# A change to a kernel

A Trainium2 kernel in raw Bass. Each change is traced through the code before it is run; then its result is given, and at the end why.

## The inputs

From the reference program:

~~~python
kernel_name = 'mk_flamingo_gated_d4_seqx_r4_73cd3e'
~~~

The reference program's inputs, by name, type and shape:

~~~text
x: float32 [16, 128, 256]
ctx_1024: float32 [16, 128, 256]
mask_BxSxS2_ik1: int32 [16, 128, 128]
g_xattn: float32 [4]
g_ffn: float32 [4]
L0_ffn_norm1_w: float32 [256]
L0_ffn_Wq: float32 [256, 256]
L0_ffn_Wk: float32 [256, 64]
L0_ffn_Wv: float32 [256, 64]
L0_ffn_Wo: float32 [256, 256]
L0_ffn_norm2_w: float32 [256]
L0_ffn_router_w: float32 [256, 8]
L0_ffn_router_b: float32 [8]
L0_ffn_W1: float32 [8, 256, 1024]
L0_ffn_b1: float32 [8, 1024]
L0_ffn_W2: float32 [8, 256, 1024]
L0_ffn_b2: float32 [8, 1024]
L0_ffn_W3: float32 [8, 1024, 256]
L0_ffn_b3: float32 [8, 256]
L1_xattn_Wq: float32 [256, 256]
L1_xattn_bq: float32 [256]
L1_xattn_Wk: float32 [256, 256]
L1_xattn_bk: float32 [256]
L1_xattn_Wv: float32 [256, 256]
L1_xattn_bv: float32 [256]
L1_xattn_Wo: float32 [256, 256]
L1_xattn_bo: float32 [256]
L1_ffn_sg_w: float32 [512, 256]
L1_ffn_su_w: float32 [512, 256]
L1_ffn_sd_w: float32 [256, 512]
L1_ffn_router_w: float32 [8, 256]
L1_ffn_routing_bias: float32 [8]
L1_ffn_wg: float32 [8, 512, 256]
L1_ffn_wu: float32 [8, 512, 256]
L1_ffn_wd: float32 [8, 256, 512]
L2_xattn_w_sim: float32 [768]
L2_xattn_b_sim: float32 [1]
L2_xattn_W_qv: float32 [1024, 256]
L2_xattn_b_qv: float32 [256]
L2_ffn_clip_x: float32 [1]
L2_ffn_clip_down: float32 [1]
L2_ffn_w_gate: float32 [704, 256]
L2_ffn_w_up: float32 [704, 256]
L2_ffn_w_down: float32 [256, 704]
L3_xattn_gamma: float32 [256]
L3_xattn_beta: float32 [256]
L3_ffn_Wg: float32 [4, 256]
L3_ffn_bg: float32 [4]
L3_ffn_Wi: float32 [1024, 256]
L3_ffn_Wo: float32 [256, 1024]
L3_ffn_A: float32 [4, 4, 256]
L3_ffn_B: float32 [4, 1024, 4]
~~~

## The kernel

This version passes the check below. Parts that the changes do not touch are left out, as marked.

~~~python
from contextlib import ExitStack
import numpy as np
import concourse.bass as bass
from concourse import mybir
ALU = mybir.AluOpType
ACT = mybir.ActivationFunctionType
AX = mybir.AxisListType.X
F32 = mybir.dt.float32
BF16 = mybir.dt.bfloat16
F32R = mybir.dt.float32r
I32 = mybir.dt.int32
U32 = mybir.dt.uint32
B, S, D = 16, 128, 256
P = 128
KD = D // P
T = B * S
# ... lines 17 to 23 left out
BANK = 512
NB = 8
ROUND = 12582912.0
SLOTS = 256
ROUTED = (2 * T + 8 * (SLOTS - 1)) // SLOTS
C_IDENT, C_DECAY, C_COS, C_SIN, C_CAUSAL, C_LESS, C_HEAD, C_IOTA, C_END = (
# ... lines 30 to 48 left out
    def __init__(self, eng, sem):
        self.eng, self.sem, self.n = eng, sem, 0
    def step(self, ins):
        ins.then_inc(self.sem, 1)
        self.n += 1
    def wait(self):
        self.eng.wait_ge(self.sem, self.n)
def build(nc, I, out):
    top = ExitStack()
    names = {}
    layer_sems = []
    def sb_in(ctx, name, shape, dt=F32):
        return ctx.enter_context(nc.sbuf_tensor(name, shape, dt))
    def sem(name):
        names[name] = names.get(name, 0) + 1
        assert names[name] == 1, name
        handle = nc.alloc_semaphore(name=name)
        layer_sems.append(handle)
        return handle
# ... lines 68 to 71 left out
    with top:
        X = sb_in(top, "X", [P, B, D])
        Z = sb_in(top, "Z", [P, B, D])
        CONST = sb_in(top, "CONST", [P, C_END])
        IDB = sb_in(top, "IDB", [P, P], BF16)
        GATES = sb_in(top, "GATES", [P, 8])
        STATS = sb_in(top, "STATS", [P, B, 6])
        MV = sb_in(top, "MV", [P, B, 2])
# ... lines 80 to 87 stand in the diff
            names["ZT"] = names.get("ZT", 0) + 1
            ZT = sb_in(ctx, f"ZT{names['ZT']}", [P, KD, T])
# ... lines 90 to 97 stand in the diff
        def stats(b, src):
            return nc.vector.bn_stats(STATS[:, b, :], src[:, b, :])
# ... lines 100 to 106 stand in the diff
                def _(sp):
                    for n in range(PARTS):
                        sp.dma_start(X[:, part(n), :], I["x"][part(n)].rearrange("b s d -> s b d")).then_inc(s_x[n], 16)
                    sp.dma_start(CONST[:, :], I["consts"]).then_inc(s_const, 16)
                    for i, g in enumerate(("g_xattn", "g_ffn")):
# ... lines 112 to 124 stand in the diff
                    nc.scalar.activation(GATES[:, :], GATES[:, :], ACT.Tanh).then_inc(s_gate, 1)
                @block.vector
                def _(dve):
                    for n in range(PARTS):
                        dve.wait_ge(s_x[n], 16)
                        for b in range(B)[part(n)]:
                            stats(b, X).then_inc(s_xs, 1)
# ... lines 132 to 155 left out
                def _(sp):
                    for dst, array in loads:
                        sp.dma_start(dst, array).then_inc(s_ld, 16)
                    if loads:
                        sp.wait_ge(s_ld, 16 * len(loads))
                @block.tensor
                def _(pe):
                    if turned:
                        for i in range(HB):
                            pe.wait_ge(s_zd, i + 1)
                            pe.wait_ge(s_za, i + 1)
                            turn_pair(i, Z, IDENT).then_inc(s_tr, 1)
# ... lines 168 to 251 left out
                def _(sp):
                    for tile, array in loads:
                        sp.dma_start(tile, array).then_inc(s_ld, 16)
                    if loads:
                        sp.wait_ge(s_ld, 16 * len(loads))
                @block.tensor
                def _(pe):
                    for i in range(pairs):
                        turn_pair(i, src, ident).then_inc(s_tr, 1)
                @block.vector
                def _(dve):
                    for i in range(0, pairs, 2):
                        dve.wait_ge(s_tr, i + 1)
                        nc.vector.tensor_copy(pair_target(dst, i), pair_bank(i, src.dtype)).then_inc(s_even, 1)
                @block.scalar
                def _(act):
                    for i in range(1, pairs, 2):
                        act.wait_ge(s_tr, i + 1)
                        nc.scalar.copy(pair_target(dst, i), pair_bank(i, src.dtype)).then_inc(s_odd, 1)
        def project(tag, W, sources, jobs_of, ones=None, loads=(), combine=None):
# ... lines 272 to 274 left out
            s_full, s_dve, s_act, s_one, s_ld = (
                sem(f"{tag}_{n}") for n in ("full", "emptied_dve", "emptied_act", "ones", "loaded"))
            emptied = lambda j: sum(jobs[i][1][4] == jobs[j][1][4] for i in range(j + 1))
            with nc.Block() as block:
                @block.sync
# ... lines 280 to 285 stand in the diff
                        pe.wait_ge(s_ld, 16 * len(loads))
                    for j, (n, (src, at, cols, r, eng, _)) in enumerate(jobs):
                        if j >= NB:
                            pe.wait_ge(s_dve if jobs[j - NB][1][4] == "dve" else s_act, emptied(j - NB))
# ... lines 290 to 310 left out
                def _(act):
                    run = empties(act, "act", s_act)
                    for n in range(BLOCKS):
                        run(n)
                @block.vector
                def _(dve):
# ... lines 317 to 323 left out
                    if combine is not None:
                        combine.end(dve)
                @block.gpsimd
# ... lines 327 to 334 stand in the diff
                if bias is None:
# ... lines 336 to 353 left out
                    def _(act):
                        act.wait_ge(s_ctx, 16)
                        for j in range(B // 2):
                            nc.scalar.activation(SQ[:, 2 * j:2 * j + 2, :], CTX[:, 2 * j:2 * j + 2, :],
                                                 ACT.Square).then_inc(s_sq, 1)
                    @block.tensor
                    def _(pe):
                        for j in range(B // 2):
                            pe.wait_ge(s_sq, j + 1)
                            nc.tensor.matmul(PS[:, j, :], CONST[:, C_DECAY:C_DECAY + P], SQ[:, 2 * j:2 * j + 2, :],
                                             start=True, stop=True).then_inc(s_r, 1)
# ... lines 365 to 382 left out
                    def _(pool):
                        for j in range(B // 2):
                            two = slice(2 * j, 2 * j + 2)
                            pool.wait_ge(s_t, j + 1)
                            nc.gpsimd.tensor_tensor(X[:, two, :], X[:, two, :], R[:, two, :], ALU.add).then_inc(s_x, 1)
# ... lines 388 to 511 left out
        def l0_attention():
            layernorm("l0a_ln", rms=True, have_stats=True)
            with ExitStack() as c:
                new_zt(c)
                AO = sb_in(c, "l0a_AO", [P, B, D])
                with ExitStack() as c2:
# ... lines 518 to 520 left out
                    with ExitStack() as c3:
                        W = sb_in(c3, "l0a_W", [P, KD, 2 * D + NG * DH])
                        XR = AO
                        with ExitStack() as c4:
# ... lines 525 to 527 left out
                            CS = sb_in(c4, "l0a_CS", [P, 4, P])
# ... lines 529 to 531 left out
                            with nc.Block() as block:
                                @block.sync
                                def _(sp):
                                    sp.dma_start(N1[:, :], I["norm1_rows"]).then_inc(s_n, 16)
                                    at = 0
                                    for w, n in (("L0_ffn_Wq", D), ("wk_rep", D), ("L0_ffn_Wv", NG * DH)):
                                        sp.dma_start(W[:, :, at:at + n],
                                                     I[w].rearrange("(k p) n -> p k n", p=P)).then_inc(s_w, 16)
# ... lines 540 to 546 stand in the diff
                                                         .rearrange("p b (i two) -> p b two i", two=2)[:, :, par, :])
                                table = lambda n: (CS[:, n, :].rearrange("p (o i) -> p o i", o=1)
# ... lines 549 to 596 left out
                                def _(pe):
                                    for i in range(B // 2):
                                        pe.wait_ge(s_xr, 2 * (i // (B // 4) + 1))
                                        turn_pair(i, XR, IDENT).then_inc(s_tr, 1)
# ... lines 601 to 630 left out
                def _(dve):
                    for j in range(B):
                        dve.wait_ge(s_full, j + 1)
                        empty(j, PS[:, j % NB, :]).then_inc(s_empty, 1)
                @block.scalar
                def _(act):
                    for j in range(B):
                        act.wait_ge(s_empty, j + 1)
                        if j >= 2:
                            act.wait_ge(s_then, j - 1)
                        then(j).then_inc(s_then, 1)
# ... lines 642 to 690 left out
                def _(pool):
                    pool.wait_ge(s_gb, 1)
                    for b in range(B):
                        nc.gpsimd.tensor_tensor(X[:, b, :], X[:, b, :], BIAS, ALU.add).then_inc(s_xb, 1)
# ... lines 695 to 709 left out
        def top_two(s_chain_name, c, dve, SRC, M8, IX, IXF, OH, experts):
# ... lines 711 to 718 left out
            iota = CONST[:, C_IOTA:C_IOTA + experts].rearrange("p (o e) -> p o e", o=1).broadcast_to([P, B, experts])
            for k in range(2):
                c.step(nc.vector.tensor_tensor(
# ... lines 722 to 728 stand in the diff
                M8 = sb_in(c, f"{tag}_M8", [P, B, 8])
                IX = sb_in(c, f"{tag}_IX", [P, B, 8], U32)
# ... lines 731 to 737 left out
                G = sb_in(c, f"{tag}_G", [P, 3, B])
                SL = sb_in(c, f"{tag}_SL", [P, 2, B, E8])
# ... lines 740 to 747 stand in the diff
                with nc.Block() as block:
                    @block.tensor
                    def _(pe):
# ... lines 751 to 754 left out
                        ins.then_inc(s_log, 1)
                        pe.wait_ge(s_sel, 1)
# ... lines 757 to 767 stand in the diff
                        if gating == "softmax":
# ... lines 769 to 774 stand in the diff
                        dve.wait_ge(s_log, 1)
# ... lines 776 to 854 left out
# ... lines 855 to 870 stand in the diff
# ... lines 871 to 874 left out
                self.s_up = [sem(f"{tag}_up_loaded{par}") for par in range(2)]
                self.s_down = [sem(f"{tag}_down_loaded{par}") for par in range(2)]
# ... lines 877 to 888 left out
            def first_tiles(self, sp):
                for j in range(2):
                    e = self.expert(sp, 0, j)
                    self.up(sp, e, j)
# ... lines 893 to 899 stand in the diff
            R = SLOTS // P
            RING = 4
            tiles = ROUTED
# ... lines 903 to 906 left out
            with ExitStack() as c:
# ... lines 908 to 912 left out
                CH = sb_in(c, f"{tag}_CH", [P, 2, KD, SLOTS], F32R)
                CL = sb_in(c, f"{tag}_CL", [P, 2, KD, SLOTS], F32R)
                SG = sb_in(c, f"{tag}_SG", [P, RING, SLOTS])
                HR = sb_in(c, f"{tag}_HR", [P, RING, SLOTS])
# ... lines 917 to 922 stand in the diff
                s_bias, s_row, s_store = ([sem(f"{tag}_{n}{par}") for par in range(2)]
                                          for n in ("down_bias", "rows_loaded", "stored"))
                (s_uh, s_ul, s_dh, s_dl, s_turn, s_ch, s_cl, s_up_done, s_silu, s_hr, s_hh, s_hl, s_y,
                 s_ycopy) = (sem(f"{tag}_{n}") for n in (
# ... lines 927 to 929 left out
# ... lines 930 to 937 stand in the diff
# ... lines 938 to 946 left out
                exists = lambda i, j: not isinstance(i, int) or 2 * i + j < tiles
                count = lambda i, j, f: NF * (2 * i + j) + f
                chunk_begun = lambda i, j, f, n: not isinstance(i, int) or count(i, j, f) >= n
                with nc.Block() as block:
# ... lines 951 to 961 stand in the diff
                                weights.up(sp, e, j)
# ... lines 963 to 970 left out
                        def down_bias(i, j):
                            e = weights.expert(sp, i, j)
                            if begun(i, j, 2):
                                sp.wait_ge(s_ycopy, 2 * i + j - 1)
# ... lines 975 to 977 left out
                        if bias:
                            down_bias(*LAST)
# ... lines 980 to 986 stand in the diff
                                for r in range(R):
                                    ins = nc.tensor.transpose(tb(j)[:, (k * R + r) * P:(k * R + r + 1) * P],
                                                              ROW[:, j % 2, r, k * P:(k + 1) * P], IDENT)
                            ins.then_inc(s_turn, 1)
# ... lines 991 to 1035 left out
                    def _(act):
# ... lines 1037 to 1065 left out
                            nc.scalar.copy(HH[:, j % 2, f, :], HR[:, f % RING, :]).then_inc(s_hh, 1)
# ... lines 1067 to 1076 stand in the diff
                                if chunk_begun(i, j, f, NF - 2):
                                    down_high(i, j - 1, f + 2)
                                if chunk_begun(i, j, f, 1):
                                    hidden_high(i, j, f - 1)
# ... lines 1081 to 1088 stand in the diff
                        turns(act, tile)
# ... lines 1090 to 1099 stand in the diff
                            j, f = j + f // NF, f % NF
                            if exists(i, j):
# ... lines 1102 to 1121 left out
                        def hidden_low(i, j, f):
                            j, f = j + f // NF, f % NF
                            dve.wait_ge(s_hh, count(i, j, f) + 1)
                            nc.vector.tensor_tensor(HL[:, j % 2, f, :], HR[:, f % RING, :],
                                                    HH[:, j % 2, f, :].bitcast(F32), ALU.subtract).then_inc(s_hl, 1)
                        def cols_low(i, j):
                            dve.wait_ge(s_ch, 2 * i + j + 1)
                            nc.vector.tensor_tensor(CL[:, j % 2, :, :], cols_v(tb(j)), CH[:, j % 2, :, :].bitcast(F32),
                                                    ALU.subtract).then_inc(s_cl, 1)
# ... lines 1131 to 1137 stand in the diff
                                ins = nc.vector.tensor_tensor(
                                    Y[:, j % 2, :, :], src,
# ... lines 1140 to 1142 left out
                            ins.then_inc(s_ycopy, 1)
# ... lines 1144 to 1158 left out
                        out_rows(*BEFORE_LAST)
# ... lines 1160 to 1196 stand in the diff
                        self.x_stats(dve, b - 1)
            def end(self, dve):
                self.x_stats(dve, B - 1)
# ... lines 1200 to 1206 stand in the diff
                                        (I["l0_b12"], I["l0_b3_rows"]))
                with ExitStack() as c2:
                    new_zt(c2)
                    XN = sb_in(c2, "l0m_XN", [P, B, D])
# ... lines 1211 to 1215 left out
                    with nc.Block() as block:
# ... lines 1217 to 1231 left out
                        def _(pe):
                            for i in range(B // 2):
                                pe.wait_ge(s_n, 2 * i + 2)
                                turn_pair(i, XN, IDENT).then_inc(s_tr, 1)
                        @block.vector
                        def _(dve):
# ... lines 1238 to 1243 left out
                            for b in range(B):
# ... lines 1245 to 1271 stand in the diff
                with ExitStack() as c1:
                    weights = ExpertWeights(c1, "l1m_e", 512, I["l1_up"], I["l1_down"], TE, None)
                    with ExitStack() as c2:
                        RW = sb_in(c2, "l1m_RW", [P, KD, 8])
                        RB = sb_in(c2, "l1m_RB", [P, 8])
                        SU = sb_in(c2, "l1m_SU", [P, KD, 2, 512])
                        SD = sb_in(c2, "l1m_SD", [P, 4, D])
                        layernorm("l1m_ln", have_stats=True, turned=True, loads=[
# ... lines 1280 to 1298 stand in the diff
                BLOCKS = (hi - lo) // R
                with ExitStack() as c:
                    CH = sb_in(c, f"{tag}_CH", [P, 2, KD, TOK], F32R)
                    CL = sb_in(c, f"{tag}_CL", [P, 2, KD, TOK], F32R)
# ... lines 1303 to 1305 left out
                    HL = sb_in(c, f"{tag}_HL", [P, 2, NF, TOK], F32R)
# ... lines 1307 to 1314 left out
                    with nc.Block() as block:
                        @block.sync
# ... lines 1317 to 1326 stand in the diff
                                for r in range(R):
# ... lines 1328 to 1440 left out
        def rows_softmax(tag, QT, extra_col, E, NMAX, mask=None, scale=1.0):
            with ExitStack() as c:
                RS = sb_in(c, f"{tag}_RS", [P, 2, B])
                LG = sb_in(c, f"{tag}_LG", [P, 4, S]) if mask else None
# ... lines 1445 to 1489 left out
                    def _(act):
                        for b in range(B):
                            act.wait_ge(s_max, b + 1)
                            src = LG[:, b % 4, :] if mask else PS[:, b % 4, 0:S]
                            nc.scalar.activation(E[:, b, :], src, ACT.Exp, bias=NMAX[:, b:b + 1],
                                                 accum_out=RS[:, 0, b:b + 1]).then_inc(s_exp, 1)
# ... lines 1496 to 1499 left out
                def _(pe):
                    for b in range(B):
                        ins = nc.tensor.transpose(PS[:, b // 4, (b % 4) * S:(b % 4 + 1) * S], E[:, b, :], IDENT)
                        if b % 4 == 3:
                            ins.then_inc(s_tr, 1)
# ... lines 1505 to 1509 left out
                def _(dve):
                    copies(dve, 0, nc.vector.tensor_copy)
                @block.scalar
                def _(act):
                    copies(act, 1, nc.scalar.copy)
# ... lines 1515 to 1569 left out
                    def _(sp):
                        for tile, array in ((WC[:, :, :], I["l2_wsim_cols"]), (W1[:, :, :, :], I["l2_w1_columns"]),
                                            (BS[:, :], I["l2_bsim_rows"]), (BQ[:, :], I["l2_bqv_rows"]),
                                            (WQ[:, :, :], I["L2_xattn_W_qv"].rearrange("(k p) n -> p k n", p=P))):
                            sp.dma_start(tile, array).then_inc(s_ld, 16)
# ... lines 1575 to 1841 left out
                def _(act):
                    for n, (src, ix) in enumerate(parts):
                        if n >= 2:
                            act.wait_ge(s_q, n - 1)
                        nc.scalar.activation(tmp(n, src), src, ACT.Identity, scale=inv_of(ix),
                                             bias=RND[0:src.shape[0], 0:1]).then_inc(s_r, 1)
# ... lines 1848 to 1859 left out
                def _(pool):
                    nc.gpsimd.partition_all_reduce(OUT[:, 2:3], PM, P, bass.bass_isa.ReduceOp.max).then_inc(s_ar, 1)
# ... lines 1862 to 1869 left out
        def l2_ffn():
# ... lines 1871 to 1873 left out
            with ExitStack() as c:
                CL = sb_in(c, "l2f_CL", [P, 2])
# ... lines 1876 to 1899 left out
                        def _(pool):
                            nc.gpsimd.memset(ONES[:, :], 1.0).then_inc(s_one, 1)
                            nc.gpsimd.memset(RND[:, :], ROUND).then_inc(s_one, 1)
                        @block.scalar
                        def _(act):
                            nc.scalar.activation(CL[:, :], CL[:, :], ACT.Exp, scale=-1.0).then_inc(s_cl, 1)
# ... lines 1906 to 2053 left out
                    def _(pool):
                        for b in range(B):
                            pool.wait_ge(s_t2, b + 1)
                            nc.gpsimd.tensor_tensor(X[:, b, :], X[:, b, :], T2(b), ALU.add).then_inc(s_x, 1)
# ... lines 2058 to 2102 left out
                    def _(sp):
                        for n in range(PARTS):
                            sp.dma_start(MI[:, n * PB:(n + 1) * PB, :],
                                         I["mask"][n * PB:(n + 1) * PB].rearrange("b q k -> q b k")).then_inc(s_mi[n], 16)
                        sp.dma_start(GB[:, :, :], I["l3_gb_rows"]).then_inc(s_gl, 16)
# ... lines 2108 to 2673 left out
        for n, steps in enumerate(layers):
# ... lines 2675 to 2705 left out
        e, _, _, ff = w.shape
        return w.reshape(e, KD, P, 2, ff).transpose(0, 2, 1, 3, 4)
    def down(w):
        e, ff, _ = w.shape
# ... lines 2710 to 2754 left out
~~~

## The check

Each version is built for the chip and then run in the instruction-level simulator with its race detector on. The run must end, and the outputs must be finite and agree with the reference within bounds. A version can fail by a data race, a semaphore race, a deadlock, NaN or inf, wrong values, a read of memory that it has not written, or a refusal by the build. The simulator fills memory that was never written with NaN and refuses most reads of bytes that still belong to an earlier tile.

## Change 1, to the kernel above

~~~diff
--- before.py
+++ after.py
@@ -80,8 +80,8 @@
         RSTD = sb_in(top, "RSTD", [P, B])
         SMALL = sb_in(top, "SMALL", [P, 4, B])
         PS = top.enter_context(nc.psum_tensor("PS", [P, NB, BANK], F32))
-        XS = nc.dram_tensor("rows_by_expert", (ROUTED * SLOTS, D), F32, kind="Internal").ap()
-        YS = nc.dram_tensor("results_by_expert", (ROUTED * SLOTS, D), F32, kind="Internal").ap()
+        TOKENS = nc.dram_tensor("rows_by_token", (T, D), F32, kind="Internal").ap()
+        YT = nc.dram_tensor("results_by_choice", (2 * T + ROUTED * SLOTS, D), F32, kind="Internal").ap()
         ZT = None
         def new_zt(ctx):
             nonlocal ZT
@@ -90,8 +90,7 @@
         IDENT = CONST[:, C_IDENT:C_IDENT + P]
         RND = sb_in(top, "RND", [P, 1])
         s_const = sem("const_loaded")
-        s_ctx, s_ctxT, s_zero = (nc.alloc_semaphore(name=n) for n in ("ctx_loaded", "ctxT_loaded", "xs_cleared"))
-        ZERO = sb_in(top, "ZERO", [P, D])
+        s_ctx, s_ctxT = (nc.alloc_semaphore(name=n) for n in ("ctx_loaded", "ctxT_loaded"))
         context = ExitStack()
         CTX = sb_in(context, "CTX", [P, B, D])
         CTXT = sb_in(context, "CTXT", [P, KD, T])
@@ -100,7 +99,7 @@
         def load():
             PARTS = 4
             s_x = [sem(f"x_loaded{n}") for n in range(PARTS)]
-            s_xs, s_gate, s_z0 = sem("x_stats"), sem("gates_done"), sem("zero_made")
+            s_xs, s_gate = sem("x_stats"), sem("gates_done")
             part = lambda n: slice(n * B // PARTS, (n + 1) * B // PARTS)
             with nc.Block() as block:
                 @block.sync
@@ -112,13 +111,6 @@
                         sp.dma_start(GATES[:, 4 * i:4 * i + 4], I[g + "_rows"]).then_inc(s_const, 16)
                     sp.dma_start(CTX[:, :, :], I["ctx_1024"].rearrange("b s d -> s b d")).then_inc(s_ctx, 16)
                     sp.dma_start(CTXT[:, :, :], I["ctx_T"].rearrange("(k p) t -> p k t", p=P)).then_inc(s_ctxT, 16)
-                    sp.wait_ge(s_z0, 1)
-                    n = XS.shape[0] // P
-                    sp.dma_start(XS.rearrange("(n p) d -> p n d", p=P),
-                                 ZERO[:, :].rearrange("p (o d) -> p o d", o=1).broadcast_to([P, n, D])).then_inc(s_zero, 16)
-                @block.gpsimd
-                def _(pool):
-                    nc.gpsimd.memset(ZERO[:, :], 0.0).then_inc(s_z0, 1)
                 @block.scalar
                 def _(act):
                     act.wait_ge(s_const, 48)
@@ -280,6 +272,8 @@
                 def _(sp):
                     for tile, array in loads:
                         sp.dma_start(tile, array).then_inc(s_ld, 16)
+                    if combine is not None:
+                        combine.load(sp)
                 @block.tensor
                 def _(pe):
                     if loads:
@@ -327,8 +321,6 @@
                 def _(pool):
                     if ones is not None:
                         nc.gpsimd.memset(ones, 1.0).then_inc(s_one, 1)
-                    if combine is not None:
-                        combine.gather(pool)
         def cols_job(src, at, dst, c, n, bias=None):
             def empty(bank):
                 target = dst[:, c, n * BANK:(n + 1) * BANK]
@@ -540,7 +532,6 @@
                                         at += n
                                     sp.wait_ge(s_w, 48)
                                     sp.wait_ge(s_ctxT, 16)
-                                    sp.wait_ge(s_zero, 16)
                                 HB = B // 2
                                 half = lambda h: slice(h * HB, (h + 1) * HB)
                                 parity = lambda h, par: (ZS[:, half(h), :]
@@ -722,7 +713,7 @@
                     OH[:, k, :, :], iota,
                     IXF[:, :, k:k + 1].broadcast_to([P, B, experts]), ALU.is_equal))
             c.wait()
-        def route(tag, RW, bias_rows, gating, gate, W12, SLOT, TE, expert_tiles):
+        def route(tag, RW, bias_rows, gating, gate, W12, ROWS, TAB, TE, expert_tiles):
             E8 = 8
             with ExitStack() as c:
                 L = sb_in(c, f"{tag}_L", [P, B, E8])
@@ -740,8 +731,25 @@
                 CMP = sb_in(c, f"{tag}_CMP", [P, expert_tiles, E8 - 1])
                 TEF = sb_in(c, f"{tag}_TEF", [P, expert_tiles])
                 IOTA_T = sb_in(c, f"{tag}_IOTA_T", [P, expert_tiles])
-                s_log, s_dve, s_sel, s_rank, s_logit, s_gate, s_iota, s_a = (
-                    sem(f"{tag}_{n}") for n in ("logits", "steps", "chosen", "ranks", "biased", "gate", "iota", "exp"))
+                CH = TAB.CHUNKS
+                SI = sb_in(c, f"{tag}_SI", [P, 2, B], I32)
+                AB = sb_in(c, f"{tag}_AB", [P, 2, 2 * B])
+                BLK = sb_in(c, f"{tag}_BLK", [P, CH])
+                POS = sb_in(c, f"{tag}_POS", [P, P])
+                PART = sb_in(c, f"{tag}_PART", [P, 1])
+                CODE = sb_in(c, f"{tag}_CODE", [P, 2 * B])
+                OB = sb_in(c, f"{tag}_OB", [P, 2 * B, P], BF16)
+                OA = sb_in(c, f"{tag}_OA", [P, 2 * B, CH], BF16)
+                OV = sb_in(c, f"{tag}_OV", [P, 2 * B, 2, CH], BF16)
+                TF = sb_in(c, f"{tag}_TF", [P, 3, CH])
+                TI = sb_in(c, f"{tag}_TI", [P, CH], U32)
+                s_log, s_dve, s_sel, s_rank, s_logit, s_gate, s_iota, s_a, s_rows, s_oa, s_ob, s_op, s_oc, s_tab = (
+                    sem(f"{tag}_{n}") for n in ("logits", "steps", "chosen", "ranks", "biased", "gate", "iota", "exp",
+                                                "rows_stored", "block_onehot", "place_onehot", "row_parts",
+                                                "block_parts", "table"))
+                QN = 2 * B // 4
+                quarter = lambda q: slice(q * QN, (q + 1) * QN)
+                table = PS[:, 3, 0:2 * CH]
                 logits = PS[:, 0, 0:B * E8].rearrange("p (b e) -> p b e", e=E8)
                 rank = PS[:, 1, 0:B * E8].rearrange("p (b e) -> p b e", e=E8)
                 sums = PS[:, 2, 0:B * E8].rearrange("p (b e) -> p b e", e=E8)
@@ -757,11 +765,35 @@
                         nc.tensor.matmul(rank, CONST[:, C_LESS:C_LESS + P], A[:, :, :],
                                          start=True, stop=True).then_inc(s_rank, 1)
                         nc.tensor.matmul(sums, ONES[:, :], A[:, :, :], start=True, stop=True).then_inc(s_rank, 1)
+                        for n in range(2 * B):
+                            if n % QN == 0:
+                                pe.wait_ge(s_ob, n // QN + 1)
+                                pe.wait_ge(s_op, n // QN + 1)
+                                pe.wait_ge(s_oc, n // QN + 1)
+                            ins = nc.tensor.matmul(table, OB[:, n, :], OV[:, n, :, :],
+                                                   start=(n == 0), stop=(n == 2 * B - 1))
+                        ins.then_inc(s_tab, 1)
+                    @block.sync
+                    def _(sp):
+                        sp.dma_start(TOKENS.rearrange("(b p) d -> p b d", p=P), ROWS[:, :, :]).then_inc(s_rows, 16)
+                        sp.wait_ge(s_rows, 16)
                     @block.gpsimd
                     def _(pool):
                         nc.gpsimd.iota(IOTA_T[:, :], pattern=[[1, expert_tiles]], base=0, channel_multiplier=0,
                                        allow_small_or_imprecise_dtypes=True).then_inc(s_iota, 1)
                         nc.gpsimd.memset(ONES[:, :], 1.0).then_inc(s_iota, 1)
+                        for tile, step, base, along in ((BLK, P, 0, 0), (POS, 1, 0, 0), (CODE, 1, -2 * B, 0),
+                                                        (PART, 1, 0, 1), (TF[:, 2, :], P, 0, 1)):
+                            nc.gpsimd.iota(tile[:, :], pattern=[[step, tile.shape[1]]], base=base,
+                                           channel_multiplier=along,
+                                           allow_small_or_imprecise_dtypes=True).then_inc(s_iota, 1)
+                        pool.wait_ge(s_iota, 7)
+                        for q in range(4):
+                            pool.wait_ge(s_oa, q + 1)
+                            nc.gpsimd.tensor_tensor(
+                                OV[:, quarter(q), 1, :], OA[:, quarter(q), :],
+                                CODE[:, quarter(q)].rearrange("p (n o) -> p n o", o=1).broadcast_to([P, QN, CH]),
+                                ALU.mult).then_inc(s_oc, 1)
                     @block.scalar
                     def _(act):
                         act.wait_ge(s_logit, 1)
@@ -769,6 +801,10 @@
                             nc.scalar.activation(G[:, 0, :], G[:, 0, :], ACT.Exp).then_inc(s_a, 1)
                         else:
                             nc.scalar.activation(L[:, :, :], L[:, :, :], ACT.Exp, scale=-1.0).then_inc(s_a, 1)
+                        act.wait_ge(s_iota, 7)
+                        for q in range(4):
+                            act.wait_ge(s_oa, q + 1)
+                            nc.scalar.mul(OV[:, quarter(q), 0, :], OA[:, quarter(q), :], PART[:, 0:1]).then_inc(s_op, 1)
                     @block.vector
                     def _(dve):
                         c = Chain(dve, s_dve)
@@ -855,16 +891,43 @@
                         for k in range(2):
                             c.step(nc.vector.tensor_reduce(G[:, k, :], SL[:, k, :, :], AX, ALU.add))
                         c.wait()
-                        for k in range(2):
-                            c.step(nc.vector.tensor_copy(SLOT[:, k, :], G[:, k, :]))
+                        slot = G[:, 0:2, :].rearrange("p k b -> p (k b)")
+                        c.step(nc.vector.tensor_copy(SI[:, :, :], G[:, 0:2, :]))
                         c.wait()
-        def scatter(pool, ROWS, SLOT, s_sc):
-            for b in range(B):
-                for k in range(2):
-                    nc.gpsimd.indirect_dma_start(
-                        out=XS[:, :], out_offset=bass.IndirectOffsetOnAxis(ap=SLOT[:, k, b:b + 1], axis=0),
-                        in_=ROWS[:, b, :], in_offset=None).then_inc(s_sc, 16)
-            pool.wait_ge(s_sc, 32 * B)
+                        c.step(nc.vector.tensor_scalar(SI[:, :, :], SI[:, :, :], P - 1, None, ALU.bitwise_and))
+                        c.wait()
+                        c.step(nc.vector.tensor_copy(AB[:, 1, :], SI[:, :, :].rearrange("p k b -> p (k b)")))
+                        c.wait()
+                        c.step(nc.vector.tensor_tensor(AB[:, 0, :], slot, AB[:, 1, :], ALU.subtract))
+                        c.wait()
+                        dve.wait_ge(s_iota, 7)
+                        row = lambda t, n: t.rearrange("p (o n) -> p o n", o=1).broadcast_to([P, QN, n])
+                        col = lambda t, n: t.rearrange("p (n o) -> p n o", o=1).broadcast_to([P, QN, n])
+                        for q in range(4):
+                            nc.vector.tensor_tensor(OA[:, quarter(q), :], row(BLK[:, :], CH),
+                                                    col(AB[:, 0, quarter(q)], CH), ALU.is_equal).then_inc(s_oa, 1)
+                            nc.vector.tensor_tensor(OB[:, quarter(q), :], row(POS[:, :], P),
+                                                    col(AB[:, 1, quarter(q)], P), ALU.is_equal).then_inc(s_ob, 1)
+                        dve.wait_ge(s_tab, 1)
+                        c.step(nc.vector.tensor_copy(TF[:, 1, :], table[:, 0:CH]))
+                        c.wait()
+                        c.step(nc.vector.scalar_tensor_tensor(out=TF[:, 0, :], in0=table[:, CH:2 * CH], scalar=float(P),
+                                                              in1=TF[:, 1, :], op0=ALU.mult, op1=ALU.add))
+                        c.wait()
+                        c.step(nc.vector.tensor_scalar(TI[:, :], TF[:, 0, :], float(2 * T), None, ALU.add))
+                        c.step(nc.vector.tensor_scalar(TF[:, 1, :], TF[:, 0, :], 0.0, None, ALU.is_equal))
+                        c.wait()
+                        c.step(nc.vector.tensor_scalar(TAB.TOKEN[:, :], TI[:, :], T - 1, None, ALU.bitwise_and))
+                        c.step(nc.vector.tensor_tensor(TF[:, 1, :], TF[:, 1, :], TF[:, 2, :], ALU.mult))
+                        c.step(nc.vector.tensor_scalar(TF[:, 0, :], TF[:, 0, :], float(2 * T), None, ALU.add))
+                        c.wait()
+                        c.step(nc.vector.tensor_tensor(TAB.CHOICE[:, :], TF[:, 0, :], TF[:, 1, :], ALU.add))
+                        c.wait()
+        class SlotTables:
+            CHUNKS = ROUTED * SLOTS // P
+            def __init__(self, c, tag):
+                self.TOKEN = sb_in(c, f"{tag}_TOKEN", [P, self.CHUNKS], U32)
+                self.CHOICE = sb_in(c, f"{tag}_CHOICE", [P, self.CHUNKS], U32)
         class ExpertWeights:
             def __init__(self, c, tag, FF, WUP, WDOWN, TE, bias):
                 self.FF, self.WUP, self.WDOWN, self.TE, self.bias = FF, WUP, WDOWN, TE, bias
@@ -893,7 +956,7 @@
                     if self.bias:
                         self.up_bias(sp, e, j)
                     self.down(sp, e, j)
-        def expert_tiles(tag, weights):
+        def expert_tiles(tag, weights, TAB):
             FF, bias, U, DN = weights.FF, weights.bias, weights.U, weights.DN
             s_up, s_down = weights.s_up, weights.s_down
             NF = FF // P
@@ -917,6 +980,8 @@
                 HH = sb_in(c, f"{tag}_HH", [P, 2, NF, SLOTS], F32R)
                 HL = sb_in(c, f"{tag}_HL", [P, 2, NF, SLOTS], F32R)
                 Y = sb_in(c, f"{tag}_Y", [P, 2, R, D])
+                AT = sb_in(c, f"{tag}_AT", [P, 2, 2, R], U32)
+                s_from, s_to = sem(f"{tag}_gather_rows"), sem(f"{tag}_put_rows")
                 if bias:
                     BU = weights.BU
                     BD = sb_in(c, f"{tag}_BD", [P, 2, D])
@@ -930,8 +995,6 @@
                 hb = lambda f: PS[:, f % RING, :]
                 tb = lambda j: PS[:, 4 + j % 2, :]
                 yb = lambda j: PS[:, 6 + j % 2, :]
-                xs_v = XS.rearrange("(t r p) d -> t p r d", r=R, p=P)
-                ys_v = YS.rearrange("(t r p) d -> t p r d", r=R, p=P)
                 cols_v = lambda v: v.rearrange("p (k s) -> p k s", k=KD)
                 def turns(eng, body):
                     for j in range(2):
@@ -951,11 +1014,6 @@
                     @block.sync
                     def _(sp):
                         def load(i, j):
-                            t = 2 * i + j
-                            if begun(i, j, 2):
-                                sp.wait_ge(s_turn, t - 1)
-                            sp.dma_start(ROW[:, j, :, :], xs_v[bass.ds(t, 1), :, :, :]
-                                         .rearrange("o p r d -> (o p) r d")).then_inc(s_row[j], 16)
                             if begun(i, j, 2):
                                 e = weights.expert(sp, i, j)
                                 sp.wait_ge(s_ul, count(i, j - 1, 0))
@@ -980,7 +1038,7 @@
                     @block.tensor
                     def _(pe):
                         def turn(i, j):
-                            pe.wait_ge(s_row[j % 2], 16 * (i + j // 2 + 1))
+                            pe.wait_ge(s_row[j % 2], 16 * R * (i + j // 2 + 1))
                             if begun(i, j, 2):
                                 pe.wait_ge(s_cl, 2 * i + j - 1)
                             for k in range(KD):
@@ -1067,10 +1125,6 @@
                         def cols_high(i, j):
                             act.wait_ge(s_turn, 2 * i + j + 1)
                             nc.scalar.copy(CH[:, j % 2, :, :], cols_v(tb(j))).then_inc(s_ch, 1)
-                        def put(i, j):
-                            act.wait_ge(s_ycopy, 2 * i + j + 1)
-                            act.dma_start(ys_v[bass.ds(2 * i + j, 1), :, :, :].rearrange("o p r d -> (o p) r d"),
-                                          Y[:, j % 2, :, :]).then_inc(s_store[j % 2], 16)
                         def tile(i, j):
                             for f in range(NF):
                                 up_high(i, j, f + 2)
@@ -1081,8 +1135,6 @@
                                 silu(i, j, f)
                                 if f == NF // 2 and exists(i, j + 1):
                                     cols_high(i, j + 1)
-                                if f == NF // 2 and begun(i, j, 2):
-                                    put(i, j - 2)
                         up_high(0, 0, 0)
                         up_high(0, 0, 1)
                         cols_high(0, 0)
@@ -1090,10 +1142,6 @@
                         hidden_high(*LAST, NF - 1)
                         for f in range(2, NF):
                             down_high(*LAST, f)
-                        put(*BEFORE_LAST)
-                        put(*LAST)
-                        for par in range(2):
-                            act.wait_ge(s_store[par], 16 * ((tiles + 1 - par) // 2))
                     @block.vector
                     def _(dve):
                         def up_low(i, j, f):
@@ -1131,7 +1179,7 @@
                         def out_rows(i, j):
                             dve.wait_ge(s_y, count(i, j + 1, 0))
                             if begun(i, j, 2):
-                                dve.wait_ge(s_store[j % 2], 16 * (i + j // 2))
+                                dve.wait_ge(s_store[j % 2], 16 * R * (i + j // 2))
                             src = yb(j).rearrange("p (r d) -> p r d", r=R)
                             if bias:
                                 dve.wait_ge(s_bias[j % 2], 16 * (i + j // 2 + 1))
@@ -1160,37 +1208,83 @@
                         out_rows(*LAST)
                     @block.gpsimd
                     def _(pool):
+                        def gather_from(i, j):
+                            t = 2 * i + j
+                            if begun(i, j, 2):
+                                pool.wait_ge(s_turn, t - 1)
+                            nc.gpsimd.tensor_copy(AT[:, 0, j % 2, :], TAB.TOKEN[:, bass.ds(R * t, R)]).then_inc(s_from, 1)
+                        def gather(j):
+                            for r in range(R):
+                                nc.gpsimd.indirect_dma_start(
+                                    out=ROW[:, j % 2, r, :], out_offset=None, in_=TOKENS[:, :],
+                                    in_offset=bass.IndirectOffsetOnAxis(ap=AT[:, 0, j % 2, r:r + 1], axis=0)
+                                ).then_inc(s_row[j % 2], 16)
+                        def put_to(i, j):
+                            if begun(i, j, 2):
+                                pool.wait_ge(s_ycopy, 2 * i + j)
+                            nc.gpsimd.tensor_copy(AT[:, 1, j % 2, :],
+                                                  TAB.CHOICE[:, bass.ds(R * (2 * i + j), R)]).then_inc(s_to, 1)
+                        def put(j):
+                            for r in range(R):
+                                nc.gpsimd.indirect_dma_start(
+                                    out=YT[:, :],
+                                    out_offset=bass.IndirectOffsetOnAxis(ap=AT[:, 1, j % 2, r:r + 1], axis=0),
+                                    in_=Y[:, j % 2, r, :], in_offset=None).then_inc(s_store[j % 2], 16)
                         def tile(i, j):
+                            t = 2 * i + j
                             for f in range(NF):
+                                if f == 1 and exists(i, j + 3):
+                                    pool.wait_ge(s_from, t + 4)
+                                if f == PUT and begun(i, j, 1):
+                                    pool.wait_ge(s_to, t)
+                                    pool.wait_ge(s_ycopy, t)
                                 pool.wait_ge(s_dh, count(i, j, f) + 1)
                                 nc.gpsimd.tensor_tensor(DL[:, f % RING, :], DN[:, j, f, :],
                                                         DH[:, f % RING, :].bitcast(F32), ALU.subtract).then_inc(s_dl, 1)
+                                if f == 0:
+                                    if exists(i, j + 3):
+                                        gather_from(i, j + 3)
+                                    if begun(i, j, 1):
+                                        put_to(i, j - 1)
+                                if f == 1 and exists(i, j + 3):
+                                    gather(j + 3)
+                                if f == PUT and begun(i, j, 1):
+                                    put(j - 1)
+                        PUT = max(3, NF // 2)
+                        for j in range(3):
+                            gather_from(0, j)
+                            pool.wait_ge(s_from, j + 1)
+                            gather(j)
                         turns(pool, tile)
+                        put_to(*LAST)
+                        pool.wait_ge(s_to, tiles)
+                        pool.wait_ge(s_ycopy, tiles)
+                        put(LAST[1])
+                        for par in range(2):
+                            pool.wait_ge(s_store[par], 16 * R * ((tiles + 1 - par) // 2))
         class Combine:
             RING = 8
-            def __init__(self, c, tag, W12, SLOT):
-                self.W12, self.SLOT = W12, SLOT
-                self.GA = sb_in(c, f"{tag}_GA", [P, self.RING, D])
+            def __init__(self, c, tag, W12):
+                self.W12 = W12
+                self.GA = sb_in(c, f"{tag}_GA", [P, self.RING, 2, D])
                 self.s_g = [sem(f"{tag}_gathered{r}") for r in range(self.RING)]
                 self.s_used, self.s_st = (sem(f"{tag}_{n}") for n in ("used", "stats"))
-            def gather(self, pool):
-                for n in range(2 * B):
-                    if n >= self.RING:
-                        pool.wait_ge(self.s_used, n - self.RING + 1)
-                    nc.gpsimd.indirect_dma_start(
-                        out=self.GA[:, n % self.RING, :], out_offset=None, in_=YS[:, :],
-                        in_offset=bass.IndirectOffsetOnAxis(ap=self.SLOT[:, n % 2, n // 2:n // 2 + 1], axis=0)
-                    ).then_inc(self.s_g[n % self.RING], 16)
+            def load(self, sp):
+                by_block = YT[0:2 * T, :].rearrange("(k b p) d -> b p k d", k=2, p=P)
+                for b in range(B):
+                    if b >= self.RING:
+                        sp.wait_ge(self.s_used, 2 * (b - self.RING + 1))
+                    sp.dma_start(self.GA[:, b % self.RING, :, :], by_block[b]).then_inc(self.s_g[b % self.RING], 16)
             def x_stats(self, dve, b):
                 dve.wait_ge(self.s_used, 2 * b + 2)
                 stats(b, X).then_inc(self.s_st, 1)
             def sequence(self, dve, b):
                 for k in range(2):
-                    n = 2 * b + k
-                    dve.wait_ge(self.s_g[n % self.RING], 16 * (n // self.RING + 1))
                     if k:
-                        dve.wait_ge(self.s_used, n)
-                    nc.vector.scalar_tensor_tensor(out=X[:, b, :], in0=self.GA[:, n % self.RING, :],
+                        dve.wait_ge(self.s_used, 2 * b + 1)
+                    else:
+                        dve.wait_ge(self.s_g[b % self.RING], 16 * (b // self.RING + 1))
+                    nc.vector.scalar_tensor_tensor(out=X[:, b, :], in0=self.GA[:, b % self.RING, k, :],
                                                    scalar=self.W12[:, k, b:b + 1], in1=X[:, b, :],
                                                    op0=ALU.mult, op1=ALU.add).then_inc(self.s_used, 1)
                     if k == 0 and b >= 1:
@@ -1200,7 +1294,7 @@
         def l0_moe():
             c = carried
             W12 = sb_in(c, "l0m_W12", [P, 2, B])
-            SLOT = sb_in(c, "l0m_SLOT", [P, 2, B], U32)
+            TAB = SlotTables(c, "l0m")
             with ExitStack() as c1:
                 TE = sb_in(c1, "l0m_TE", [P, ROUTED], I32)
                 weights = ExpertWeights(c1, "l0m_e", 1024, I["l0_up"], I["l0_down"], TE,
@@ -1245,27 +1339,24 @@
                                 nc.vector.scalar_tensor_tensor(out=XN[:, b, :], in0=Z[:, b, :],
                                                                scalar=SMALL[:, 3, b:b + 1], in1=N2[:, :],
                                                                op0=ALU.mult, op1=ALU.mult).then_inc(s_n, 1)
-                    route("l0m_r", RW, RB[:, :], "softmax", 4, W12, SLOT, TE, ROUTED)
-                    s_sc, s_xh = sem("l0m_scattered"), sem("l0m_x_h")
+                    route("l0m_r", RW, RB[:, :], "softmax", 4, W12, XN, TAB, TE, ROUTED)
+                    s_xh = sem("l0m_x_h")
                     with nc.Block() as block:
                         @block.sync
                         def _(sp):
                             weights.first_tiles(sp)
-                        @block.gpsimd
-                        def _(pool):
-                            scatter(pool, XN, SLOT, s_sc)
                         @block.vector
                         def _(dve):
                             nc.vector.scalar_tensor_tensor(out=X[:, :, :], in0=Z[:, :, :], scalar=GATES[:, 4:5],
                                                            in1=X[:, :, :], op0=ALU.mult, op1=ALU.add).then_inc(s_xh, 1)
-                expert_tiles("l0m_e", weights)
+                expert_tiles("l0m_e", weights, TAB)
             l1_tiles()
             with ExitStack() as c1:
-                l1_keys_values(Combine(c1, "l0m_c", W12, SLOT))
+                l1_keys_values(Combine(c1, "l0m_c", W12))
         def l1_moe():
             with ExitStack() as c:
                 W12 = sb_in(c, "l1m_W12", [P, 2, B])
-                SLOT = sb_in(c, "l1m_SLOT", [P, 2, B], U32)
+                TAB = SlotTables(c, "l1m")
                 TE = sb_in(c, "l1m_TE", [P, ROUTED], I32)
                 new_zt(c)
                 shared = SharedExpert(c, "l1m_sh", 512, 5)
@@ -1280,19 +1371,17 @@
                             (RB[:, :], I["l1_rb_rows"]),
                             (RW[:, :, :], I["l1_rw_t"].rearrange("(k p) n -> p k n", p=P)),
                             (SU[:, :, :, :], I["l1_shared_up"]), (SD[:, :, :], I["l1_shared_down"])])
-                        route("l1m_r", RW, RB[:, :], "sigmoid", 5, W12, SLOT, TE, ROUTED)
-                        s_sc = sem("l1m_scattered")
-                        shared.run("l1m_sh1", 0, B // 2, split=(SU, SD), on_sp=weights.first_tiles,
-                                   on_pool=lambda pool: scatter(pool, Z, SLOT, s_sc))
-                    expert_tiles("l1m_e", weights)
-                combine = Combine(c, "l1m_c", W12, SLOT)
-                shared.run("l1m_sh2", B // 2, B, on_pool=combine.gather, combine=combine)
+                        route("l1m_r", RW, RB[:, :], "sigmoid", 5, W12, Z, TAB, TE, ROUTED)
+                        shared.run("l1m_sh1", 0, B // 2, split=(SU, SD), on_sp=weights.first_tiles)
+                    expert_tiles("l1m_e", weights, TAB)
+                combine = Combine(c, "l1m_c", W12)
+                shared.run("l1m_sh2", B // 2, B, on_sp=combine.load, combine=combine)
         class SharedExpert:
             def __init__(self, c, tag, FF, gate):
                 self.FF, self.gate = FF, gate
                 self.UH, self.UL = (sb_in(c, f"{tag}_U{n}", [P, KD, 2, FF], F32R) for n in "HL")
                 self.DH, self.DL = (sb_in(c, f"{tag}_D{n}", [P, FF // P, D], F32R) for n in "HL")
-            def run(self, tag, lo, hi, split=None, on_sp=None, on_pool=None, combine=None):
+            def run(self, tag, lo, hi, split=None, on_sp=None, combine=None):
                 UH, UL, DH, DL = self.UH, self.UL, self.DH, self.DL
                 NF, TOK = self.FF // P, 256
                 R = TOK // P
@@ -1317,10 +1406,6 @@
                         def _(sp):
                             if on_sp is not None:
                                 on_sp(sp)
-                        @block.gpsimd
-                        def _(pool):
-                            if on_pool is not None:
-                                on_pool(pool)
                         @block.tensor
                         def _(pe):
                             def down(n):
~~~

### Trace

1. Hunks, in order.
   - DRAM `XS`/`YS` become `TOKENS` (2048 rows) and `YT`.
   - `ZERO`, its memset, its store and the `s_zero` wait go.
   - `project` calls `combine.load(sp)` instead of `combine.gather(pool)`.
   - `route` gains SI, AB, BLK, POS, PART, CODE, OB, OA, OV, TF, TI, six semaphores and PS bank 3. It stores `ROWS` to `TOKENS` and builds TOKEN and CHOICE.
   - `scatter` goes and `SlotTables` comes.
   - `expert_tiles` gains AT, `s_from` and `s_to`. Row loads and result stores move to indirect DMAs on Pool, and row/store counts become 16*R.
   - `Combine` reads `YT` by block on SP, with GA at 8 x 2 x 256.
   - The two MoE functions and `SharedExpert.run` are rewired.

2. Constants. T = 2048 and ROUTED = (4096+2040)//256 = 23. CHUNKS = 5888/128 = 46, and YT has 4096+5888 = 9984 rows. `table` is 92 fp32 words, inside one 512-word bank. The printed neighbours use banks 0, 1 and 2.

3. Table values. CODE is n-32, so -32..-1, and PART is 0..127; both are exact in bf16. For n = k*16+b the table gives p + 128(n-32), which is choice-4096, from -4096 to -1. An empty slot gives 0, so the `is_equal` test with 0.0 is unambiguous. TI is the choice, or 4096 when empty. `& 2047` gives b*128+p, or 0 when empty, matching `"(b p) d -> p b d"`. An empty slot's CHOICE is 4096+slot, at most 9983. Indices stay unique and inside YT.

4. Who writes the table inputs? Pool increments `s_iota` seven times (IOTA_T, ONES, then five), and DVE, ACT and Pool all wait for 7. Each OA quarter increments `s_oa` before ACT writes half 0 and Pool writes half 1 of OV. PE waits for ob, op and oc at n = 0, 8, 16 and 24. The last matmul increments `s_tab`; the Trainium skill's TensorE page says matmuls complete in program order. DVE then reads bank 3. Pool never touches PSUM. The DVE chain separates dependent steps by `c.wait()`: TI and the new TF[1] both read TF[0], and TF[0] changes only after the next wait. This closes.

5. Does the TOKENS store finish before a gather? `sp.wait_ge(s_rows, 16)` ends SP's part of the block. Padding now gathers token 0, which is finite, so the removed zeroing leaves no unwritten row to read.

6. Row gathers, R = 2. The prologue fills tiles 0, 1, 2. `gather_from(0, 2)` waits `s_turn` >= 1, and turn 0 waited for `s_row[0]` >= 32, so ROW slot 0 and AT slot 0 are free. In tile 0, f = 0 copies AT for tile 3 after `s_turn` >= 2, and f = 1 waits `s_from` >= 4. At tile 10, tile 13's copy waits `s_turn` >= 12, so turn 11 is done. At tile 19, `exists` admits tile 22; at static tile 20 it refuses 23. PE's wait of 32*(i+j//2+1) matches two increments per tile. For a dynamic i, `exists` is always true; the loop bound in `turns` is among the left-out lines, so nothing is concluded there.

7. Can Pool block the pipeline at `f == PUT`? PUT is 4 for NF = 8 and 3 for NF = 4. Tile t waits `s_to` >= t and `s_ycopy` >= t. At t = 1, `put_to(0)` has raised `s_to` to 1. `out_rows(0)` needs the downs of tile 0, whose DL Pool has already issued. DVE's placement of `out_rows` is left out; no cycle is visible in the printed lines.

8. Result stores and Y. `out_rows(t)` waits `s_store` for 32*(t//2), so the put of t-2 has ended before Y's slot is rewritten. At t = 2 that is 32; at t = 22 it is 352. The final waits are 32*12 = 384 for parity 0 and 32*11 = 352 for parity 1, matching 12 and 11 tiles. Y is protected.

9. Is AT's put slot equally protected? `put_to` for tile u writes `AT[:, 1, u % 2, :]`, last the offset operand of `put` for tile u-2. Its guard is `pool.wait_ge(s_ycopy, 2 * i + j)`, value u. Value u means `out_rows(u-1)` has ended, and that waited for the store of tile u-3, of the other parity. With u = 2, `s_ycopy` >= 2 follows `out_rows(1)`, which waits for no store. Put 0 was issued in Pool tile 1, and nothing shows its completion. With u = 12, `s_ycopy` >= 12 proves stores through 9, while slot 0 belongs to put 10. With u = 22 it proves store 19, while put 20 is wanted.

10. Does another wait on Pool close it? Pool had already waited `s_ycopy` >= u at PUT of tile u, so the guard in `put_to(u)` adds nothing. `out_rows(u)` would carry the proof, but its wait comes at PUT of tile u+1, after the f = 0 copy. `s_dh` for (u+1, 0) comes from ACT's down rounding; the printed lines tie it to no `s_store`. Only DVE and the closing lines wait on `s_store`. Could issue order suffice? Q7 cores generate the descriptors, but the skill states no point before DMA completion at which the offsets are finished with. It also warns that consecutive Pool instructions do not synchronise the cores. The copy over AT is therefore unordered with the indirect DMA's offset read.

11. Combine. Block b waits `s_g[b % 8]` for 16 or 32. SP reloads slot 0 for b = 8 after `s_used` >= 2, both uses of block 0; for b = 15 it waits 16. Choices k*2048+b*128+p match `"(k b p) d -> b p k d"`. Pool ends `expert_tiles` waiting for all stores, so YT is complete. GA grows by 8 KiB; the space total cannot be formed from the printed lines.

12. Weighing. The arithmetic, the row gathers, the Y slots and the combine hold. The one fault found is the put offset slot: its guard is one tile short, on every schedule, from tile 2 onwards. Values would normally survive, since a put has most of a tile to finish, so a race report is the expected first failure. The doubt is whether the offset operand counts as read until the DMA completes. The forecast is a data race on AT.

Verdict before the run: it fails with a data race (chance of passing: 42 in 100).

### Result

The version failed with a data race.

~~~text
RaceCondition: Single-core race (core 0)
WRITE(l0m_e_AT) without proper synchronization with prior op READ(l0m_e_AT) that updates l0m_e_stored0 to 16, but this WRITE only waited on l0m_e_stored0 >= 0.
Prior Instruction I-5742 :  PL DMACopy out=[dt.float32@results_by_choice_set:[[256, 9984], [1, 256]]] in=[dt.float32@l0m_e_Y_set:[[1024, 128], [1, 256]], dt.uint32@l0m_e_AT_set+4:[[8, 128], [1, 1]], R[Pool_last_index_5740]] queue=qPoolDynamic mode=Copy oob_is_err=True cce_op=AluOpType.bypass single_packet=False ant_dge_precooked=False  update:S[l0m_e_stored0]+=16
Current Instruction I-5849 :  PL TensorCopy out=[dt.uint32@l0m_e_AT_set+4:[[8, 128], [1, 2]]] in=[dt.uint32@l0m_CHOICE_set:R[Pool_tmp_5854][[46, 128], [1, 2]]]  update:S[l0m_e_put_rows]++1
~~~

## Trying a fix

Step 9 found this fault. I-5742 is a `put` reading `l0m_e_AT`; I-5849 is the `put_to` copy that waited only for `l0m_e_stored0` >= 0. The guard needs the same-parity store count, 16 * R * (i + j // 2); a larger `s_ycopy` count would stall Pool before its own later work.

~~~diff
--- before.py
+++ after.py
@@ -1222,5 +1222,5 @@
                         def put_to(i, j):
                             if begun(i, j, 2):
-                                pool.wait_ge(s_ycopy, 2 * i + j)
+                                pool.wait_ge(s_store[j % 2], 16 * R * (i + j // 2))
                             nc.gpsimd.tensor_copy(AT[:, 1, j % 2, :],
                                                   TAB.CHOICE[:, bass.ds(R * (2 * i + j), R)]).then_inc(s_to, 1)
~~~

For tile 2 the guard asks 32, which both DMAs of put 0 supply; for tile 22 it asks 352, through put 20. With j = -1 the parity is 1 and the count 32 * (i - 1), still right. Those puts were issued a tile earlier, so Pool waits on nothing behind itself. Gather slots are covered by `s_turn`. The remaining risk is a later fault in the combine or layer 1 that this race hid. Chance of passing: 82 in 100.

The patched version passed the check.

The run confirms that the wait on `s_store[j % 2]` ends this race, and the check reports no second fault behind it; the patched version was not run on a chip. It cures the fault and keeps the change. The try's "issued a tile earlier" is short: `put(0)` falls in tile 1 and its slot's copy in tile 3. Its claim that a larger `s_ycopy` count "would stall Pool" rests on the left-out placement of `out_rows`.

## Why change 1 failed

The deciding rule comes from the checker's message: the offset operand of an indirect DMA counts as read until that DMA's completion is proven, here by a wait for its own semaphore increment. Pool may wait for it directly, or wait for an engine that has itself waited for it, as `s_turn` does for the gather slots. Issue on the same Pool queue does not order it.

Before the change the offsets lay in `SLOT`, computed once by `route` and not reused as a ring, and `scatter` ended with a wait for all of `s_sc`. No rewrite needed a guard.

Harm on a chip remains unclear.

The trace in hindsight. The forecast of a race on AT was right. Step 9 decided it, with its u = 2 case, and step 10 correctly ruled out Pool's own earlier waits.

Step 12's "a put has most of a tile to finish" is too short. `put(0)` is issued at PUT of tile 1 and the copy comes at f = 0 of tile 3, so the copy is 12 chunk steps later for NF = 8, one and a half tiles, and 5 for NF = 4.

The result settles the doubt left in step 12 as far as the check goes. Step 7 rested on the left-out placement of `out_rows`, and steps 6 and 9 on the left-out definition of `begun`; the patched version passed with both as they stand.

To carry over. When a change adds a small reused buffer holding the offsets of indirect DMAs, check that each rewrite of a slot is ordered after the completion of the DMA that last used that same slot, for example by a wait on that DMA's semaphore or through another engine that made such a wait. For a borrowed semaphore, compute which tile its value really proves.
